# A change to a kernel

A Trainium2 kernel in Tile. Each change is traced through the code before it is run; then its result is given, and at the end why.

## The inputs

From the reference program:

~~~python
kernel_name = 'mk_seq_preln_d2_jaxref_r8_d271b7'
~~~

The reference program's inputs, by name, type and shape:

~~~text
L0_attn_u: float32 [8, 512, 128]
L0_attn_W_in: float32 [128, 128]
L0_attn_W_out: float32 [128, 128]
L0_attn_Wp: float32 [384, 128]
L0_attn_bp: float32 [384]
L0_attn_alpha_log: float32 [128]
L0_attn_delta_bias: float32 [128]
L0_attn_log_gamma: float32 []
L0_ffn_W: float32 [8, 128, 128]
L0_ffn_b: float32 [8, 128]
L0_ffn_logits: float32 [8]
L0_ffn_u: float32 [8]
L1_attn_ln_g: float32 [128]
L1_attn_ln_b: float32 [128]
L1_attn_w_qkvb: float32 [128, 512]
L1_attn_b_qkvb: float32 [512]
L1_attn_w_out: float32 [128, 128]
L1_attn_b_out: float32 [128]
L1_ffn_w_router: float32 [128, 8]
L1_ffn_w1: float32 [8, 128, 512]
L1_ffn_b1: float32 [8, 512]
L1_ffn_w2: float32 [8, 512, 128]
L1_ffn_b2: float32 [8, 128]
~~~

## The kernel

This version passes the check below.

~~~python
from contextlib import ExitStack
import concourse.bass as bass
import concourse.tile as tile
from concourse import mybir
from concourse.masks import make_identity
from concourse._compat import with_exitstack
F32 = mybir.dt.float32
U32 = mybir.dt.uint32
AF = mybir.ActivationFunctionType
ALU = mybir.AluOpType
AX = mybir.AxisListType
P = 128
NH = 16
DH = 8
TC = 64
HALF = TC // 2
BL = 4
NR = 2 * DH
NE = 8
NHB = 4
SQUARINGS = 24
TINY = 1e-30
LN_EPS = 1e-5
NORM_EPS = 1e-6
EPS_A = 1e-4
EPS = 1e-12
@with_exitstack
def seq_kernel(
    ctx: ExitStack,
    tc: tile.TileContext,
    u: bass.AP,
    W_in: bass.AP,
    W_out: bass.AP,
    Wp: bass.AP,
    bp: bass.AP,
    alpha_log: bass.AP,
    delta_bias: bass.AP,
    log_gamma: bass.AP,
    ffn_W: bass.AP,
    ffn_b: bass.AP,
    ffn_logits: bass.AP,
    ffn_u: bass.AP,
    ln_g: bass.AP,
    ln_b: bass.AP,
    w_qkvb: bass.AP,
    b_qkvb: bass.AP,
    w_out: bass.AP,
    b_out: bass.AP,
    w_router: bass.AP,
    w1: bass.AP,
    b1: bass.AP,
    w2: bass.AP,
    b2: bass.AP,
    out: bass.AP,
):
    nc = tc.nc
    B, T, D = u.shape
    NT = B // 2
    NG = T // TC
    N = B * TC
    NB = N // BL
    HN = N // 2
    QB = B // 2
    const = ctx.enter_context(tc.tile_pool(name="const", bufs=1))
    pipe = ctx.enter_context(tc.tile_pool(name="pipe", bufs=1))
    small = ctx.enter_context(tc.tile_pool(name="small", bufs=2))
    scanp = ctx.enter_context(tc.tile_pool(name="scan", bufs=2))
    dram = ctx.enter_context(tc.tile_pool(name="dram", bufs=2, space=bass.MemoryType.DRAM))
    ps_mm = ctx.enter_context(tc.tile_pool(name="ps_mm", bufs=2, space=bass.MemoryType.PSUM))
    ps_st = ctx.enter_context(tc.tile_pool(name="ps_st", bufs=1, space=bass.MemoryType.PSUM))
    ps_h = ctx.enter_context(tc.tile_pool(name="ps_h", bufs=2, space=bass.MemoryType.PSUM))
    ps_o = ctx.enter_context(tc.tile_pool(name="ps_o", bufs=2, space=bass.MemoryType.PSUM))
    def ctile(shape, name, dtype=F32):
        return const.tile(shape, dtype, tag=name, name=name)
    def ptile(shape, tag, bufs=1, dtype=F32):
        return pipe.tile(shape, dtype, tag=tag, name=tag, bufs=bufs)
    def stile(shape, tag, dtype=F32):
        return small.tile(shape, dtype, tag=tag, name=tag)
    def mm_tile():
        return ps_mm.tile([P, N], F32, tag="mm", name="mm")
    def ph_tile():
        return ps_h.tile([P, N], F32, tag="ph", name="ph")
    def po_tile():
        return ps_o.tile([P, N], F32, tag="po", name="po")
    def of_sequence(tile_, g, dram_):
        v = tile_.rearrange("p (h c) d -> p h c d", c=2)
        for b in range(B):
            rows_b = slice(b % QB * HALF, (b % QB + 1) * HALF)
            yield (
                v[rows_b, :, b // QB, :],
                dram_[b, g * TC : (g + 1) * TC, :].rearrange("(h t) d -> t h d", h=2),
            )
    def load_x(g):
        x = ptile([P, NT, D], "x", 2)
        for dst, src in of_sequence(x, g, u):
            nc.sync.dma_start(dst, src)
        return x
    w_both = ptile([P, 2, P], "hid", 2 * NHB)
    nc.sync.dma_start(w_both[:, 0, :], W_in)
    nc.sync.dma_start(w_both[:, 1, :], W_out)
    first_x = load_x(0)
    wp_raw = ptile([P, 3, D], "hid", 2 * NHB)
    nc.sync.dma_start(wp_raw, Wp.rearrange("(c p) d -> p c d", p=P))
    R_BP, R_AL, R_DB, R_G, R_B, R_QKVB, R_B1 = 0, 3, 4, 5, 6, 7, 11
    n_rows = R_B1 + NE * NHB
    rows = ptile([n_rows, P], "hid", 2 * NHB)
    nc.scalar.dma_start(rows[R_BP : R_BP + 3], bp.rearrange("(c p) -> c p", p=P))
    for r, v in ((R_AL, alpha_log), (R_DB, delta_bias), (R_G, ln_g), (R_B, ln_b)):
        nc.scalar.dma_start(rows[r : r + 1], v.rearrange("(c p) -> c p", p=P))
    nc.scalar.dma_start(rows[R_QKVB : R_QKVB + 4], b_qkvb.rearrange("(c p) -> c p", p=P))
    nc.scalar.dma_start(rows[R_B1:], b1.rearrange("e (c p) -> (e c) p", p=P))
    lg_col = ctile([P, 1], "lg_col")
    nc.scalar.dma_start(lg_col, log_gamma.to_broadcast([P, 1]))
    pick = ctile([P, 2, NE], "pick")
    nc.scalar.dma_start(pick[:, 0, :], ffn_logits.partition_broadcast(P))
    nc.scalar.dma_start(pick[:, 1, :], ffn_u.partition_broadcast(P))
    wqkvb = ctile([P, 4 * P], "wqkvb")
    nc.sync.dma_start(wqkvb, w_qkvb)
    wo = ctile([P, P], "wo")
    nc.sync.dma_start(wo, w_out)
    wr = ctile([P, NE], "wr")
    nc.sync.dma_start(wr, w_router)
    b2_sb = ctile([NE, D], "b2_sb")
    nc.sync.dma_start(b2_sb, b2)
    bout_bc = ctile([P, D], "bout_bc")
    nc.sync.dma_start(bout_bc, b_out.partition_broadcast(P))
    w1_sb = ctile([P, NE, NHB * P], "w1_sb")
    w2_sb = ctile([P, NE, NHB, D], "w2_sb")
    for h in range(2):
        e = slice(h * NE // 2, (h + 1) * NE // 2)
        nc.sync.dma_start(w1_sb[:, e], w1[e].rearrange("e d f -> d e f"))
        nc.sync.dma_start(w2_sb[:, e], w2[e].rearrange("e (c p) o -> p e c o", p=P))
    ident = ctile([P, P], "ident")
    make_identity(nc, ident)
    ones = ptile([P, P], "hid", 2 * NHB)
    nc.vector.memset(ones, 1.0)
    mhalf = ctile([P, NT], "mhalf")
    nc.vector.memset(mhalf, -0.5)
    eps_col = ctile([P, 1], "eps_col")
    nc.vector.memset(eps_col, EPS)
    head_ones = ctile([P, P], "head_ones")
    nc.gpsimd.memset(head_ones, 1.0)
    for base_, step in ((0, 1), (DH - 1, -1)):
        nc.gpsimd.affine_select(
            out=head_ones.rearrange("p (h i) -> p h i", i=DH),
            in_=head_ones.rearrange("p (h i) -> p h i", i=DH),
            pattern=[[-DH * step, NH], [0, DH]],
            compare_op=ALU.is_ge,
            fill=0.0,
            base=base_,
            channel_multiplier=step,
        )
    iota8i = ctile([P, NE], "iota8i", U32)
    nc.gpsimd.iota(iota8i, pattern=[[1, NE]], base=0, channel_multiplier=0)
    iota8 = ctile([P, NE], "iota8")
    nc.vector.tensor_copy(iota8, iota8i)
    iotapi = ctile([P, 1], "iotapi", U32)
    nc.gpsimd.iota(iotapi, pattern=[[0, 1]], base=0, channel_multiplier=1)
    iotap = ctile([P, 1], "iotap")
    nc.vector.tensor_copy(iotap, iotapi)
    st = [ps_st.tile([P, N], F32, tag=f"st{i}", name=f"st{i}") for i in range(2)]
    NS = DH * B * (BL + 1)
    def terms(n):
        return st[n % 2][:, 0:NS].rearrange("p (jb s) -> p jb s", s=BL + 1)
    def w_of(n):
        return st[n % 2][:, NS : NS + B * BL].rearrange("p (b t) -> p b t", t=BL)
    u_16 = st[1][:, NS + B * BL : NS + 5 * B * BL].rearrange("p (b t) -> p b t", b=B)
    nc.vector.memset(st[0], 0.0)
    nc.vector.memset(st[1], 0.0)
    t_mats = []
    for i in range(2):
        t_mats.append(ctile([P, NB, BL * BL], f"tmat{i}"))
        nc.gpsimd.memset(t_mats[i], 0.0)
    so = ctile([P, 26 * HN], "so")
    decay = ctile([P, B, TC + 1], "decay")
    nc.vector.memset(decay[:, :, 0:1], 0.0)
    wT = ctile([P, 5, P], "wT")
    pw = mm_tile()
    for c in range(3):
        nc.tensor.transpose(pw[:, c * P : (c + 1) * P], wp_raw[:, c, :], ident)
    nc.tensor.transpose(pw[:, 3 * P : 4 * P], w_both[:, 0, :], ident)
    nc.vector.tensor_copy(wT[:, 0:4, :], pw.rearrange("p (c k) -> p c k", k=P))
    pr = mm_tile()
    nc.tensor.transpose(pr[:, 0:P], w_both[:, 1, :], ident)
    nc.tensor.transpose(pr[:, P : P + n_rows], rows, ident[:n_rows, :n_rows])
    nc.vector.tensor_copy(wT[:, 4, :], pr[:, 0:P])
    cols = ctile([P, n_rows], "cols")
    nc.vector.tensor_copy(cols, pr[:, P : P + n_rows])
    def col(r):
        return cols[:, r : r + 1]
    dbias = ctile([P, 1], "dbias")
    nc.vector.tensor_add(dbias, col(R_BP), col(R_DB))
    nbq = ctile([P, 1], "nbq")
    nc.vector.tensor_scalar_mul(nbq, col(R_QKVB), -1.0)
    def softplus(dst, absx, relux):
        nc.scalar.activation(absx, absx, AF.Exp, scale=-1.0)
        nc.scalar.activation(absx, absx, AF.Ln, bias=1.0)
        nc.gpsimd.tensor_add(dst, absx, relux)
    nalpha = ctile([P, 1], "nalpha")
    sp_a = ctile([P, 2], "sp_a")
    nc.scalar.preload_act_table_set("natural_log_exp_and_others")
    nc.scalar.activation(sp_a[:, 0:1], col(R_AL), AF.Abs)
    nc.vector.tensor_scalar_max(sp_a[:, 1:2], col(R_AL), 0.0)
    softplus(nalpha, sp_a[:, 0:1], sp_a[:, 1:2])
    nc.vector.tensor_scalar_mul(nalpha, nalpha, -1.0)
    pk = ctile([P, 6], "pk")
    sc = ctile([P, NE], "sc")
    ex = ctile([P, NE], "ex")
    nc.vector.tensor_reduce(pk[:, 0:1], pick[:, 0, :], AX.X, ALU.max)
    nc.vector.tensor_scalar_sub(sc, pick[:, 0, :], pk[:, 0:1])
    nc.scalar.activation(ex, sc, AF.Exp)
    nc.vector.tensor_reduce(pk[:, 1:2], ex, AX.X, ALU.add)
    nc.scalar.activation(pk[:, 2:3], pk[:, 1:2], AF.Ln)
    nc.vector.tensor_scalar_sub(sc, sc, pk[:, 2:3])
    nc.scalar.activation(ex, pick[:, 1, :], AF.Ln)
    nc.scalar.activation(ex, ex, AF.Ln, scale=-1.0)
    nc.vector.tensor_sub(sc, sc, ex)
    top = ctile([P, 8], "top")
    topi = ctile([P, 8], "topi", U32)
    nc.vector.max(out=top, in_=sc)
    nc.vector.max_index(out=topi, in_max=top, in_values=sc)
    nc.vector.tensor_copy(pk[:, 3:4], topi[:, 0:1])
    nc.vector.scalar_tensor_tensor(pk[:, 4:5], pk[:, 3:4], float(D), iotap, ALU.mult, ALU.add)
    w_row = ctile([P, 1], "w_row", U32)
    nc.vector.tensor_copy(w_row, pk[:, 4:5])
    b_row = ctile([P, 1], "b_row", U32)
    nc.vector.tensor_copy(b_row, topi[:, 0:1])
    wsel = ctile([P, D], "wsel")
    bsel = ctile([P, D], "bsel")
    for dst, src, row in (
        (wsel, ffn_W.rearrange("e d f -> (e d) f"), w_row),
        (bsel, ffn_b, b_row),
    ):
        nc.gpsimd.indirect_dma_start(
            out=dst[:, :],
            out_offset=None,
            in_=src,
            in_offset=bass.IndirectOffsetOnAxis(ap=row[:, :1], axis=0),
        )
    sp = ctile([P, 24], "sp")
    smax, rmax, tr0, rtr, sums, lam, sig = (sp[:, i : i + 2] for i in (0, 2, 4, 6, 8, 12, 14))
    nc.vector.tensor_reduce(smax, w_both, AX.X, ALU.max, apply_absolute_value=True)
    pm = ph_tile()
    nc.tensor.transpose(pm[0:2, 0:P], smax, ident)
    diag = ctile([2, 4], "diag")
    nc.vector.tensor_reduce(diag[:, 0:1], pm[0:2, 0:P], AX.X, ALU.max)
    nc.vector.tensor_scalar(diag[:, 2:4], ident[0:2, 0:2], diag[:, 0:1], None, ALU.mult)
    pm = ph_tile()
    nc.tensor.matmul(pm[:, 0:2], lhsT=ones[0:2, :], rhs=diag[:, 2:4], start=True, stop=True)
    nc.vector.tensor_scalar_max(smax, pm[:, 0:2], TINY)
    nc.vector.reciprocal(rmax, smax)
    a0 = ptile([P, 2, P], "x3")
    sq_tmp = ptile([P, 2, P], "xne")
    def over_both(v):
        return v.unsqueeze(2).to_broadcast([P, 2, P])
    def trace_of(dst, src, masks):
        nc.vector.tensor_mul(sq_tmp, src, masks)
        part = stile([P, 2], "part")
        nc.vector.tensor_reduce(part, sq_tmp, AX.X, ALU.add)
        pt = ph_tile()
        nc.tensor.matmul(pt[:, 0:2], lhsT=ones, rhs=part, start=True, stop=True)
        nc.vector.tensor_scalar_max(dst, pt[:, 0:2], TINY)
    def squared(src):
        pq = ph_tile()
        for i in range(2):
            nc.tensor.matmul(
                pq[:, i * P : (i + 1) * P], lhsT=src[:, i, :], rhs=src[:, i, :], start=True, stop=True
            )
        return pq[:, 0 : 2 * P].rearrange("p (i k) -> p i k", k=P)
    eye_both = ident.unsqueeze(1).to_broadcast([P, 2, P])
    cur = ptile([P, 2, P], "part", 2)
    nc.vector.tensor_mul(cur, w_both, over_both(rmax))
    for step in range(SQUARINGS + 1):
        sq = squared(cur)
        cur = a0 if step == 0 else ptile([P, 2, P], "part", 2)
        if step % 3 == 0:
            nc.vector.tensor_copy(cur, sq)
            trace_of(tr0 if step == 0 else rtr, cur, eye_both)
            nc.vector.reciprocal(rtr, tr0 if step == 0 else rtr)
            nc.vector.tensor_mul(cur, cur, over_both(rtr))
        else:
            nc.vector.tensor_copy(cur, sq)
    trace_of(sums, cur, a0)
    trace_of(rtr, cur, eye_both)
    nc.vector.reciprocal(rtr, rtr)
    nc.vector.tensor_mul(lam, sums, rtr)
    nc.vector.tensor_mul(lam, lam, tr0)
    half = ctile([P, 2], "half")
    nc.vector.memset(half, 0.5)
    nc.gpsimd.tensor_tensor(sig, lam, half, ALU.pow)
    nc.gpsimd.tensor_mul(sig, sig, smax)
    nc.gpsimd.tensor_scalar_max(sig, sig, 1.0)
    gain = ctile([P, 1], "gain")
    nc.gpsimd.tensor_mul(gain, sig[:, 0:1], sig[:, 1:2])
    nc.vector.reciprocal(gain, gain)
    nc.scalar.activation(lg_col, lg_col, AF.Exp)
    nc.gpsimd.tensor_mul(gain, gain, lg_col)
    def statistics(src, part="b"):
        st = stile([P, NT, 6], "st" + part)
        mv = stile([P, NT, 2], "mv" + part)
        for i in range(NT):
            nc.vector.bn_stats(st[:, i, :], src[:, i, :])
            nc.vector.bn_aggr(mv[:, i, :], st[:, i, :])
        rstd = stile([P, NT], "rstd" + part)
        nc.gpsimd.tensor_scalar_add(rstd, mv[:, :, 1], LN_EPS)
        nc.gpsimd.tensor_tensor(rstd, rstd, mhalf, ALU.pow)
        return mv, rstd
    def normalised(src, mv, rstd, part="b"):
        shift = stile([P, NT], "shift" + part)
        nc.vector.scalar_tensor_tensor(shift, mv[:, :, 0], -1.0, rstd, ALU.mult, ALU.mult)
        xn = ptile([P, NT, D], "xn" + part)
        for i in range(NT):
            nc.scalar.activation(
                xn[:, i, :], src[:, i, :], AF.Identity, bias=shift[:, i : i + 1], scale=rstd[:, i : i + 1]
            )
        return xn
    def transposed(xn, psum=mm_tile):
        pt = psum()
        for i in range(NT):
            nc.tensor.transpose(pt[:, i * P : (i + 1) * P], xn[:, i, :], ident)
        return pt
    def project(weights, xT):
        pt = mm_tile()
        nc.tensor.matmul(pt, lhsT=weights, rhs=xT, start=True, stop=True)
        return pt
    def tokens_out(xT, weights, psum=mm_tile):
        pt = psum()
        for i in range(NT):
            nc.tensor.matmul(
                pt[:, i * P : (i + 1) * P], lhsT=xT[:, i * P : (i + 1) * P], rhs=weights, start=True, stop=True
            )
        return pt.rearrange("p (i d) -> p i d", d=D)
    def over_tiles(v):
        return v.unsqueeze(1).to_broadcast([P, NT, D])
    z_prev = None
    def ssm(x):
        nonlocal z_prev
        mv, rstd = statistics(x)
        xT = ptile([P, N], "xT")
        nc.scalar.copy(xT, transposed(normalised(x, mv, rstd)))
        pd = project(wT[:, 0, :], xT)
        t1 = ptile([P, N], "a1")
        t2 = ptile([P, N], "a2")
        nc.vector.tensor_scalar(t2, pd, dbias, 0.0, ALU.add, ALU.max)
        nc.scalar.preload_act_table_set("natural_log_exp_and_others")
        nc.scalar.activation(t1, pd, AF.Abs, bias=dbias)
        softplus(t1, t1, t2)
        nc.scalar.activation(t1, t1, AF.Exp, scale=nalpha)
        nc.vector.tensor_scalar_min(t1, t1, 1.0 - EPS_A)
        tb = ptile([P, N], "a3")
        nc.scalar.activation(tb, project(wT[:, 1, :], xT), AF.Tanh, bias=col(R_BP + 1))
        tcc = ptile([P, N], "a4")
        nc.scalar.activation(tcc, project(wT[:, 2, :], xT), AF.Tanh, bias=col(R_BP + 2))
        pu = project(wT[:, 3, :], xT)
        a2 = ptile([P, N], "a5")
        nc.scalar.activation(a2, t1, AF.Square)
        r = ptile([P, N], "a6")
        nc.scalar.activation(r, tb, AF.Square)
        p = ptile([P, N], "a7")
        nc.scalar.activation(p, tcc, AF.Square)
        nc.gpsimd.tensor_add(p, p, a2)
        nc.gpsimd.tensor_mul(a2, a2, r)
        d = t2
        nc.vector.tensor_sub(d, p, r)
        nc.vector.tensor_mul(d, d, d)
        nc.vector.scalar_tensor_tensor(d, a2, 4.0, d, ALU.mult, ALU.add)
        nc.scalar.activation(d, d, AF.Ln, bias=eps_col)
        nc.scalar.activation(d, d, AF.Exp, scale=0.5)
        nc.gpsimd.tensor_add(p, p, r)
        nc.vector.tensor_add(p, p, d)
        nc.vector.tensor_scalar(p, p, 0.5, EPS, ALU.mult, ALU.add)
        nc.vector.tensor_scalar_max(p, p, 1.0)
        nc.scalar.activation(p, p, AF.Ln)
        nc.scalar.activation(p, p, AF.Exp, scale=-0.5)
        def by_half(v):
            return v.rearrange("p (h b t) -> p h b t", h=2, b=B)
        def steps_of(v):
            return v.rearrange("p b (h t) -> p h b t", h=2)
        nc.vector.tensor_mul(steps_of(decay[:, :, 1:]), by_half(t1), by_half(p))
        nc.gpsimd.tensor_mul(tb, tb, p)
        nc.gpsimd.tensor_mul(tcc, tcc, p)
        drive = ptile([P, B, TC + 1], "drive")
        nc.vector.tensor_mul(steps_of(drive[:, :, 1:]), by_half(tb), by_half(pu))
        z = ptile([P, B, TC + 1], "z")
        if z_prev is None:
            nc.vector.memset(drive[:, :, 0:1], 0.0)
        else:
            nc.vector.tensor_copy(drive[:, :, 0:1], z_prev[:, :, TC : TC + 1])
        nc.vector.tensor_tensor_scan(
            z.rearrange("p b t -> p (b t)"),
            decay.rearrange("p b t -> p (b t)"),
            drive.rearrange("p b t -> p (b t)"),
            0.0,
            ALU.mult,
            ALU.add,
        )
        z_prev = z
        nc.gpsimd.tensor_mul(by_half(r), by_half(tcc), steps_of(z[:, :, 0:TC]))
        x1 = ptile([P, NT, D], "x1")
        nc.vector.scalar_tensor_tensor(x1, tokens_out(r, wT[:, 4, :]), gain, x, ALU.mult, ALU.add)
        return x1
    def linear(x1):
        mv, rstd = statistics(x1)
        xT = ptile([P, N], "xT")
        nc.vector.tensor_copy(xT, transposed(normalised(x1, mv, rstd)))
        x1b = ptile([P, NT, D], "a3")
        nc.gpsimd.tensor_add(x1b, x1, over_tiles(bsel))
        x2 = ptile([P, NT, D], "x2")
        nc.vector.tensor_add(x2, tokens_out(xT, wsel), x1b)
        return x2
    def by_block(v):
        return v.rearrange("p (k t) -> p k t", t=BL)
    def delta_in(g, x2):
        mv, rstd = statistics(x2)
        rstd2 = stile([P, NT], "rstd2")
        nc.gpsimd.tensor_mul(rstd2, rstd, rstd)
        nc.gpsimd.tensor_mul(rstd2, rstd2, mv[:, :, 1])
        nc.gpsimd.tensor_scalar_add(rstd2, rstd2, LN_EPS)
        nc.gpsimd.tensor_tensor(rstd2, rstd2, mhalf, ALU.pow)
        xin = normalised(x2, mv, rstd)
        xh = ptile([P, NT, D], "x1")
        for i in range(NT):
            nc.scalar.mul(xh[:, i, :], xin[:, i, :], rstd2[:, i : i + 1])
        base = ptile([P, NT, D], "base", 2)
        nc.gpsimd.tensor_add(base, x2, xin)
        nc.gpsimd.tensor_add(base, base, over_tiles(bout_bc))
        nT = ptile([P, N], "a1")
        nc.scalar.activation(nT, transposed(xh), AF.Identity, bias=col(R_B), scale=col(R_G))
        kn = ptile([P, N], "kn")
        n2 = ptile([P, N], "a2")
        pk_ = project(wqkvb[:, P : 2 * P], nT)
        nc.scalar.activation(kn, pk_, AF.Identity, bias=col(R_QKVB + 1))
        nc.scalar.activation(n2, pk_, AF.Square, bias=col(R_QKVB + 1))
        pn = project(head_ones, n2)
        nc.vector.tensor_scalar_max(n2, pn, NORM_EPS * NORM_EPS)
        nc.scalar.activation(n2, n2, AF.Ln)
        nc.scalar.activation(n2, n2, AF.Exp, scale=-0.5)
        nc.gpsimd.tensor_mul(kn, kn, n2)
        qn = ptile([P, N], "qn")
        nc.scalar.activation(qn, project(wqkvb[:, 0:P], nT), AF.Identity, bias=nbq, scale=-1.0)
        beta = ptile([P, N], "beta")
        nc.scalar.activation(beta, project(wqkvb[:, 3 * P : 4 * P], nT), AF.Sigmoid, bias=col(R_QKVB + 3))
        vals = ptile([P, N], "vals", 2)
        nc.scalar.activation(
            vals, project(wqkvb[:, 2 * P : 3 * P], nT), AF.Identity, bias=col(R_QKVB + 2)
        )
        scratch = dram.tile([2, 2, P, HN], F32, tag="scratch", name="scratch")
        for x, src in enumerate((qn, kn)):
            nc.sync.dma_start(
                scratch[x].rearrange("h p c -> p h c"), src.rearrange("p (h c) -> p h c", h=2)
            )
        kb, qb, bb = by_block(kn), by_block(qn), by_block(beta)
        pa, pb, pc, pd = (ptile([P, N], t) for t in ("a3", "a4", "a5", "a6"))
        nc.gpsimd.tensor_mul(pa, qn, kn)
        pb, pc, pd = by_block(pb), by_block(pc), by_block(pd)
        nc.gpsimd.tensor_mul(pd[:, :, 0:3], kb[:, :, 1:4], kb[:, :, 0:3])
        nc.gpsimd.tensor_mul(pd[:, :, 3:4], kb[:, :, 3:4], kb[:, :, 0:1])
        nc.gpsimd.tensor_mul(pc[:, :, 2:4], kb[:, :, 2:4], kb[:, :, 0:2])
        nc.gpsimd.tensor_mul(pc[:, :, 0:2], qb[:, :, 2:4], kb[:, :, 0:2])
        nc.gpsimd.tensor_mul(pb[:, :, 0:3], qb[:, :, 1:4], kb[:, :, 0:3])
        nc.gpsimd.tensor_mul(pb[:, :, 3:4], qb[:, :, 3:4], kb[:, :, 0:1])
        tm = t_mats[g % 2]
        planes = ptile([P, 2 * N + N // 2], "planes", 2)
        flat = lambda v: v.rearrange("p k t -> p (k t)")
        a1 = ptile([P, NB, 4], "a7")
        an = ptile([P, NB, 4], "a1")
        a2, n2_ = an[:, :, 0:2], an[:, :, 2:4]
        ps = by_block(project(head_ones, flat(pd)))
        nc.scalar.copy(a1, ps)
        ps = by_block(project(head_ones, flat(pc)))
        nc.scalar.copy(a2, ps[:, :, 2:4])
        nc.scalar.copy(planes[:, 2 * N :].rearrange("p (k t) -> p k t", t=2), ps[:, :, 0:2])
        nc.scalar.mul(tm[:, :, 0 : BL * BL : BL + 1], bb, -1.0)
        nc.gpsimd.tensor_mul(a1[:, :, 0:3], a1[:, :, 0:3], bb[:, :, 1:4])
        nc.gpsimd.tensor_mul(a1[:, :, 3:4], a1[:, :, 3:4], bb[:, :, 3:4])
        nc.gpsimd.tensor_mul(a2, a2, bb[:, :, 2:4])
        nc.gpsimd.tensor_mul(tm[:, :, 4:15:5], a1[:, :, 0:3], bb[:, :, 0:3])
        nc.gpsimd.tensor_mul(n2_, a1[:, :, 1:3], a1[:, :, 0:2])
        nc.gpsimd.tensor_sub(n2_, a2, n2_)
        nc.gpsimd.tensor_mul(tm[:, :, 8:14:5], n2_, bb[:, :, 0:2])
        nc.gpsimd.tensor_mul(a2[:, :, 1:2], a2[:, :, 1:2], a1[:, :, 0:1])
        nc.gpsimd.tensor_mul(n2_[:, :, 0:1], n2_[:, :, 0:1], a1[:, :, 2:3])
        nc.gpsimd.tensor_sub(a1[:, :, 3:4], a1[:, :, 3:4], a2[:, :, 1:2])
        nc.gpsimd.tensor_sub(a1[:, :, 3:4], a1[:, :, 3:4], n2_[:, :, 0:1])
        nc.gpsimd.tensor_mul(tm[:, :, 12:13], a1[:, :, 3:4], bb[:, :, 0:1])
        nc.scalar.copy(planes[:, 0:N], project(head_ones, pa))
        nc.scalar.copy(planes[:, N : 2 * N], project(head_ones, flat(pb)))
        return scratch, vals, planes, base
    n_block = 0
    def delta_rule(g, scratch, vals, planes):
        nonlocal n_block
        tm = t_mats[g % 2].rearrange("p (h b k) s -> p h b k s", h=2, b=B)
        xo = ptile([P, N], "xo", 2)
        upd = ptile([P, N], "upd")
        for h in range(2):
            cols_h = slice(h * HN, (h + 1) * HN)
            kq = scanp.tile([P, NR * HN], F32, tag="kq", name="kq")
            xq, xk = h, 1 - h
            q0, w0, v0 = ((0, 9, 17), (18, 8, 8))[h]
            for x, src in ((xq, scratch[0, h]), (xk, scratch[1, h])):
                spread = bass.AP(src.tensor, src.offset, [[DH * HN, NH], [0, DH], [1, DH * HN]])
                nc.sync.dma_start(kq[:, x * DH * HN : (x + 1) * DH * HN], spread)
            nc.sync.dma_start(so[:, v0 * HN : (v0 + 1) * HN], vals[:, cols_h])
            kq_v = kq.rearrange("p (x jb t) -> p x jb t", x=2, t=HALF)
            kq_k = kq_v[:, xk].rearrange("p (j b) t -> p j b t", b=B)
            so_0 = so[:, 9 * h * HN : 9 * h * HN + 1]
            so_v = bass.AP(
                so_0.tensor,
                so_0.offset,
                [list(so_0.ap[0]), [9 * HN, 2], [HALF, DH * B], [1, HALF]],
            )
            so_r = so[:, w0 * HN : (w0 + 9) * HN].rearrange("p (r b t) -> p b t r", b=B, t=HALF)
            for k in range(HALF // BL):
                n = n_block
                n_block += 1
                ts = slice(k * BL, (k + 1) * BL)
                sum_n, w = terms(n), w_of(n)
                u4 = u_16[:, :, n % 4 * BL : (n % 4 + 1) * BL]
                state = sum_n[:, :, BL].unsqueeze(1).unsqueeze(3).to_broadcast([P, 2, DH * B, BL])
                nc.vector.tensor_mul(so_v[:, :, :, ts], kq_v[:, :, :, ts], state)
                nc.vector.tensor_reduce(w, so_r[:, :, ts, :], AX.X, ALU.add)
                prod = scanp.tile([P, B, BL, BL], F32, tag="prod", name="prod", bufs=1)
                nc.vector.tensor_mul(
                    prod,
                    tm[:, h, :, k, :].rearrange("p b (t s) -> p b t s", s=BL),
                    w.unsqueeze(2).to_broadcast([P, B, BL, BL]),
                )
                nc.vector.tensor_reduce(u4, prod, AX.X, ALU.add)
                nc.vector.tensor_mul(
                    sum_n[:, :, 0:BL].rearrange("p (j b) t -> p j b t", b=B),
                    kq_k[:, :, :, ts],
                    u4.unsqueeze(1).to_broadcast([P, DH, B, BL]),
                )
                nc.vector.tensor_reduce(terms(n + 1)[:, :, BL], sum_n, AX.X, ALU.add)
                if n % 4 == 3:
                    t4 = slice((k - 3) * BL, (k + 1) * BL)
                    nc.scalar.copy(upd[:, cols_h].rearrange("p (b t) -> p b t", b=B)[:, :, t4], u_16)
            uh = by_block(upd[:, cols_h])
            d0 = by_block(planes[:, cols_h])
            d13 = by_block(planes[:, N:][:, cols_h])
            d2 = planes[:, 2 * N + h * HN // 2 :][:, 0 : HN // 2].rearrange("p (k t) -> p k t", t=2)
            parts = (
                (d0, uh, slice(0, 4)),
                (d13[:, :, 0:3], uh[:, :, 0:3], slice(1, 4)),
                (d2, uh[:, :, 0:2], slice(2, 4)),
                (d13[:, :, 3:4], uh[:, :, 0:1], slice(3, 4)),
            )
            pt = po_tile()
            for j in range(DH):
                nc.tensor.matmul(
                    pt[:, 0:HN],
                    lhsT=wo,
                    rhs=so[:, (q0 + j) * HN : (q0 + j + 1) * HN],
                    start=(j == 0),
                    stop=False,
                )
            for qk, us, t in parts:
                nc.gpsimd.tensor_mul(qk, qk, us)
                nc.tensor.matmul(
                    by_block(pt[:, 0:HN])[:, :, t], lhsT=wo, rhs=qk, start=False, stop=(t.start == 3)
                )
            nc.scalar.copy(xo[:, cols_h], pt[:, 0:HN])
        return xo
    def experts(g, xo, base):
        x3 = ptile([P, NT, D], "x3")
        pt = po_tile()
        for i in range(NT):
            nc.tensor.transpose(pt[:, i * P : (i + 1) * P], xo[:, i * P : (i + 1) * P], ident)
        nc.vector.tensor_add(x3, pt.rearrange("p (i d) -> p i d", d=D), base)
        mv, rstd = statistics(x3, "e")
        x3T = ptile([P, N], "x3T")
        nc.vector.tensor_copy(x3T, transposed(normalised(x3, mv, rstd, "e"), po_tile))
        pl = po_tile()
        for i in range(NT):
            nc.tensor.matmul(
                pl[:, i * NE : (i + 1) * NE], lhsT=x3T[:, i * P : (i + 1) * P], rhs=wr, start=True, stop=True
            )
        pl = pl[:, 0 : NT * NE].rearrange("p (i e) -> p i e", e=NE)
        def over_experts(v):
            return v.unsqueeze(2).to_broadcast([P, NT, NE])
        stat = stile([P, NT], "stat")
        prob = stile([P, NT, NE], "prob")
        nc.vector.tensor_reduce(stat, pl, AX.X, ALU.max)
        nc.vector.tensor_sub(prob, pl, over_experts(stat))
        nc.scalar.activation(prob, prob, AF.Exp)
        nc.vector.tensor_reduce(stat, prob, AX.X, ALU.add)
        nc.vector.reciprocal(stat, stat)
        nc.vector.tensor_mul(prob, prob, over_experts(stat))
        best = stile([P, NT, 8], "best")
        besti = stile([P, NT, 8], "besti", U32)
        for i in range(NT):
            nc.vector.max(out=best[:, i, :], in_=prob[:, i, :])
            nc.vector.max_index(out=besti[:, i, :], in_max=best[:, i, :], in_values=prob[:, i, :])
        nc.vector.tensor_copy(best, besti)
        chosen = stile([P, 2, NT, NE], "chosen")
        for c in range(2):
            nc.vector.tensor_tensor(
                chosen[:, c],
                iota8.unsqueeze(1).to_broadcast([P, NT, NE]),
                over_experts(best[:, :, c]),
                ALU.is_equal,
            )
        nc.vector.tensor_add(chosen[:, 0], chosen[:, 0], chosen[:, 1])
        nc.vector.tensor_mul(prob, prob, chosen[:, 0])
        pt = po_tile()
        for i in range(NT):
            nc.tensor.transpose(pt[0:NE, i * P : (i + 1) * P], prob[:, i, :], ident)
        probT = ptile([NE, N], "xne")
        nc.scalar.copy(probT, pt[0:NE, :])
        acc = ptile([P, NT, D], "acc")
        nc.vector.tensor_add(acc, tokens_out(probT, b2_sb, po_tile), x3)
        def hidden_of(e):
            hidden = []
            for c in range(NHB):
                ph = ph_tile()
                nc.tensor.matmul(ph, lhsT=w1_sb[:, e, c * P : (c + 1) * P], rhs=x3T, start=True, stop=True)
                hid = ptile([P, N], "hid", 2 * NHB)
                nc.scalar.activation(hid, ph, AF.Gelu_apprx_tanh, bias=col(R_B1 + e * NHB + c))
                hidden.append(hid)
            return hidden
        following = hidden_of(0)
        for e in range(NE):
            hidden = following
            if e + 1 < NE:
                following = hidden_of(e + 1)
            po = po_tile().rearrange("p (i d) -> p i d", d=D)
            for i in range(NT):
                for c in range(NHB):
                    nc.tensor.matmul(
                        po[:, i, :],
                        lhsT=hidden[c][:, i * P : (i + 1) * P],
                        rhs=w2_sb[:, e, c, :],
                        start=(c == 0),
                        stop=(c == NHB - 1),
                    )
            part = ptile([P, NT, D], "part", 2)
            nc.vector.tensor_mul(part, po, prob[:, :, e : e + 1].to_broadcast([P, NT, D]))
            nc.gpsimd.tensor_add(acc, acc, part)
        for src, dst in of_sequence(acc, g, out):
            nc.sync.dma_start(dst, src)
    def before(g):
        return delta_in(g, linear(ssm(first_x if g == 0 else load_x(g))))
    ready, done = before(0), None
    for g in range(NG):
        scratch, vals, planes, base = ready
        if g + 1 < NG:
            ready = before(g + 1)
        xo = delta_rule(g, scratch, vals, planes)
        if done is not None:
            experts(*done)
        done = (g, xo, base)
    experts(*done)
_INS = [
    "L0_attn_u",
    "L0_attn_W_in",
    "L0_attn_W_out",
    "L0_attn_Wp",
    "L0_attn_bp",
    "L0_attn_alpha_log",
    "L0_attn_delta_bias",
    "L0_attn_log_gamma",
    "L0_ffn_W",
    "L0_ffn_b",
    "L0_ffn_logits",
    "L0_ffn_u",
    "L1_attn_ln_g",
    "L1_attn_ln_b",
    "L1_attn_w_qkvb",
    "L1_attn_b_qkvb",
    "L1_attn_w_out",
    "L1_attn_b_out",
    "L1_ffn_w_router",
    "L1_ffn_w1",
    "L1_ffn_b1",
    "L1_ffn_w2",
    "L1_ffn_b2",
]
_OUTS = [((8, 512, 128), "float32")]
def kernel(**inputs):
    import numpy as _np
    import concourse.bacc as _bacc
    import concourse.tile as _tile
    from concourse import mybir as _mybir
    from concourse.bass_utils import run_bass_kernel_spmd as _run
    nc = _bacc.Bacc("TRN2", target_bir_lowering=False, num_devices=1)
    arrays, args = {}, []
    for name in _INS:
        a = _np.asarray(inputs[name])
        a = _np.ascontiguousarray(a.reshape(1, 1) if a.ndim == 0 else a)
        arrays[f"in_{name}_dram"] = a
        args.append(nc.dram_tensor(f"in_{name}_dram", a.shape, _mybir.dt.from_np(a.dtype), kind="ExternalInput").ap())
    for i, (shape, dtype) in enumerate(_OUTS):
        dt = _mybir.dt.from_np(_np.dtype(dtype))
        args.append(nc.dram_tensor(f"out_{i}_dram", shape, dt, kind="ExternalOutput").ap())
    with _tile.TileContext(nc) as tc:
        seq_kernel(tc, *args)
    r = _run(nc, [arrays], core_ids=[0])
    got = tuple(r.results[0][f"out_{i}_dram"] for i in range(len(_OUTS)))
    return got[0]
~~~

## The check

Each version is built for the chip and then run in the instruction-level simulator with its race detector on. The run must end, and the outputs must be finite and agree with the reference within bounds. A version can fail by a data race, a semaphore race, a deadlock, NaN or inf, wrong values, a read of memory that it has not written, or a refusal by the build. The simulator fills memory that was never written with NaN and refuses most reads of bytes that still belong to an earlier tile. Tile gives a tile its slot at its first write; tiles of one tag take their slots in the order in which the code first writes them, while other ready work may be reordered; a deadlock over slots is found when the kernel is built. The race detector takes semaphore waits and drains, with what follows from them, as order. Queue order serves between TensorE's matmuls and transposes, except in the row-tile case below; on another engine it does not order a compute instruction's write after an earlier compute instruction's read, whatever the distance. It also counts as data races, when nothing orders them, two engines on one PSUM bank and 32-partition quadrant, reads included; two matmuls from different row tiles of one tiling mode into one bank and quadrant; and two Pool instructions in which different Q7 cores both read or both write the same 16 partitions, the cores being counted from each operand's start partition. A wait on an engine's compute instruction covers its earlier compute instructions. Most reads of SBUF or PSUM bytes last written under another tensor's name are refused, padding included.

## Change 1, to the kernel above

~~~diff
--- before.py
+++ after.py
@@ -6,6 +6,7 @@
 from concourse._compat import with_exitstack
 F32 = mybir.dt.float32
 U32 = mybir.dt.uint32
+I32 = mybir.dt.int32
 AF = mybir.ActivationFunctionType
 ALU = mybir.AluOpType
 AX = mybir.AxisListType
@@ -19,6 +20,7 @@
 NE = 8
 NHB = 4
 SQUARINGS = 24
+GROUPS = (2, 2, 2, 1, 1)
 TINY = 1e-30
 LN_EPS = 1e-5
 NORM_EPS = 1e-6
@@ -60,12 +62,19 @@
     N = B * TC
     NB = N // BL
     HN = N // 2
+    CH = [i for i, n in enumerate(GROUPS) for _ in range(n)]
+    assert len(CH) == NG
+    MAXT = max(GROUPS) * NT
+    def blocks_of(n):
+        return (2 * n * N - NE) // P + NE
+    MAXB = blocks_of(max(GROUPS))
     QB = B // 2
     const = ctx.enter_context(tc.tile_pool(name="const", bufs=1))
     pipe = ctx.enter_context(tc.tile_pool(name="pipe", bufs=1))
     small = ctx.enter_context(tc.tile_pool(name="small", bufs=2))
     scanp = ctx.enter_context(tc.tile_pool(name="scan", bufs=2))
     dram = ctx.enter_context(tc.tile_pool(name="dram", bufs=2, space=bass.MemoryType.DRAM))
+    tables = ctx.enter_context(tc.tile_pool(name="tables", bufs=1, space=bass.MemoryType.DRAM))
     ps_mm = ctx.enter_context(tc.tile_pool(name="ps_mm", bufs=2, space=bass.MemoryType.PSUM))
     ps_st = ctx.enter_context(tc.tile_pool(name="ps_st", bufs=1, space=bass.MemoryType.PSUM))
     ps_h = ctx.enter_context(tc.tile_pool(name="ps_h", bufs=2, space=bass.MemoryType.PSUM))
@@ -76,6 +85,8 @@
         return pipe.tile(shape, dtype, tag=tag, name=tag, bufs=bufs)
     def stile(shape, tag, dtype=F32):
         return small.tile(shape, dtype, tag=tag, name=tag)
+    def gtile(shape, tag, dtype=F32):
+        return small.tile(shape, dtype, tag=tag, name=tag, bufs=1)
     def mm_tile():
         return ps_mm.tile([P, N], F32, tag="mm", name="mm")
     def ph_tile():
@@ -91,19 +102,19 @@
                 dram_[b, g * TC : (g + 1) * TC, :].rearrange("(h t) d -> t h d", h=2),
             )
     def load_x(g):
-        x = ptile([P, NT, D], "x", 2)
+        x = ptile([P, NT, D], "x")
         for dst, src in of_sequence(x, g, u):
             nc.sync.dma_start(dst, src)
         return x
-    w_both = ptile([P, 2, P], "hid", 2 * NHB)
+    w_both = ptile([P, 2, P], "hid", 3)
     nc.sync.dma_start(w_both[:, 0, :], W_in)
     nc.sync.dma_start(w_both[:, 1, :], W_out)
     first_x = load_x(0)
-    wp_raw = ptile([P, 3, D], "hid", 2 * NHB)
+    wp_raw = ptile([P, 3, D], "hid", 3)
     nc.sync.dma_start(wp_raw, Wp.rearrange("(c p) d -> p c d", p=P))
     R_BP, R_AL, R_DB, R_G, R_B, R_QKVB, R_B1 = 0, 3, 4, 5, 6, 7, 11
     n_rows = R_B1 + NE * NHB
-    rows = ptile([n_rows, P], "hid", 2 * NHB)
+    rows = ptile([n_rows, P], "hid", 3)
     nc.scalar.dma_start(rows[R_BP : R_BP + 3], bp.rearrange("(c p) -> c p", p=P))
     for r, v in ((R_AL, alpha_log), (R_DB, delta_bias), (R_G, ln_g), (R_B, ln_b)):
         nc.scalar.dma_start(rows[r : r + 1], v.rearrange("(c p) -> c p", p=P))
@@ -124,15 +135,13 @@
     nc.sync.dma_start(b2_sb, b2)
     bout_bc = ctile([P, D], "bout_bc")
     nc.sync.dma_start(bout_bc, b_out.partition_broadcast(P))
-    w1_sb = ctile([P, NE, NHB * P], "w1_sb")
     w2_sb = ctile([P, NE, NHB, D], "w2_sb")
     for h in range(2):
         e = slice(h * NE // 2, (h + 1) * NE // 2)
-        nc.sync.dma_start(w1_sb[:, e], w1[e].rearrange("e d f -> d e f"))
         nc.sync.dma_start(w2_sb[:, e], w2[e].rearrange("e (c p) o -> p e c o", p=P))
     ident = ctile([P, P], "ident")
     make_identity(nc, ident)
-    ones = ptile([P, P], "hid", 2 * NHB)
+    ones = ctile([P, P], "ones")
     nc.vector.memset(ones, 1.0)
     mhalf = ctile([P, NT], "mhalf")
     nc.vector.memset(mhalf, -0.5)
@@ -154,6 +163,26 @@
     nc.gpsimd.iota(iota8i, pattern=[[1, NE]], base=0, channel_multiplier=0)
     iota8 = ctile([P, NE], "iota8")
     nc.vector.tensor_copy(iota8, iota8i)
+    before_ones = ctile([P, P], "before_ones")
+    nc.gpsimd.memset(before_ones, 1.0)
+    nc.gpsimd.affine_select(
+        out=before_ones,
+        in_=before_ones,
+        pattern=[[1, P]],
+        compare_op=ALU.is_gt,
+        fill=0.0,
+        base=0,
+        channel_multiplier=-1,
+    )
+    iotabi = ctile([P, MAXB + 1], "iotabi", U32)
+    nc.gpsimd.iota(iotabi, pattern=[[1, MAXB + 1]], base=0, channel_multiplier=0)
+    iotab = ctile([P, MAXB + 1], "iotab")
+    nc.vector.tensor_copy(iotab, iotabi)
+    thresholds = ctile([P, MAXT], "thresholds")
+    nc.vector.tensor_scalar_mul(thresholds, iotab[:, 0:MAXT], float(P))
+    follows = ctile([P, NE, MAXT], "follows")
+    nc.vector.memset(follows, 1.0)
+    nc.vector.memset(follows[:, :, 0:1], 0.0)
     iotapi = ctile([P, 1], "iotapi", U32)
     nc.gpsimd.iota(iotapi, pattern=[[0, 1]], base=0, channel_multiplier=1)
     iotap = ctile([P, 1], "iotap")
@@ -188,6 +217,13 @@
     nc.vector.tensor_copy(cols, pr[:, P : P + n_rows])
     def col(r):
         return cols[:, r : r + 1]
+    FW = NHB * P + NHB
+    w1b_dram = tables.tile([NE * P, FW], F32, tag="w1b_dram", name="w1b_dram")
+    nc.sync.dma_start(w1b_dram[:, 0 : NHB * P], w1.rearrange("e d f -> (e d) f"))
+    nc.sync.dma_start(
+        w1b_dram[:, NHB * P :].rearrange("(e p) c -> p e c", p=P),
+        cols[:, R_B1:].rearrange("p (e c) -> p e c", c=NHB),
+    )
     dbias = ctile([P, 1], "dbias")
     nc.vector.tensor_add(dbias, col(R_BP), col(R_DB))
     nbq = ctile([P, 1], "nbq")
@@ -250,7 +286,7 @@
     nc.vector.tensor_scalar_max(smax, pm[:, 0:2], TINY)
     nc.vector.reciprocal(rmax, smax)
     a0 = ptile([P, 2, P], "x3")
-    sq_tmp = ptile([P, 2, P], "xne")
+    sq_tmp = ptile([P, 2, P], "yb")
     def over_both(v):
         return v.unsqueeze(2).to_broadcast([P, 2, P])
     def trace_of(dst, src, masks):
@@ -268,11 +304,11 @@
             )
         return pq[:, 0 : 2 * P].rearrange("p (i k) -> p i k", k=P)
     eye_both = ident.unsqueeze(1).to_broadcast([P, 2, P])
-    cur = ptile([P, 2, P], "part", 2)
+    cur = ptile([P, 2, P], "xbT", 2)
     nc.vector.tensor_mul(cur, w_both, over_both(rmax))
     for step in range(SQUARINGS + 1):
         sq = squared(cur)
-        cur = a0 if step == 0 else ptile([P, 2, P], "part", 2)
+        cur = a0 if step == 0 else ptile([P, 2, P], "xbT", 2)
         if step % 3 == 0:
             nc.vector.tensor_copy(cur, sq)
             trace_of(tr0 if step == 0 else rtr, cur, eye_both)
@@ -305,10 +341,10 @@
         nc.gpsimd.tensor_scalar_add(rstd, mv[:, :, 1], LN_EPS)
         nc.gpsimd.tensor_tensor(rstd, rstd, mhalf, ALU.pow)
         return mv, rstd
-    def normalised(src, mv, rstd, part="b"):
+    def normalised(src, mv, rstd, part="b", bufs=1):
         shift = stile([P, NT], "shift" + part)
         nc.vector.scalar_tensor_tensor(shift, mv[:, :, 0], -1.0, rstd, ALU.mult, ALU.mult)
-        xn = ptile([P, NT, D], "xn" + part)
+        xn = ptile([P, NT, D], "xn" + part, bufs)
         for i in range(NT):
             nc.scalar.activation(
                 xn[:, i, :], src[:, i, :], AF.Identity, bias=shift[:, i : i + 1], scale=rstd[:, i : i + 1]
@@ -440,7 +476,7 @@
         nc.scalar.activation(qn, project(wqkvb[:, 0:P], nT), AF.Identity, bias=nbq, scale=-1.0)
         beta = ptile([P, N], "beta")
         nc.scalar.activation(beta, project(wqkvb[:, 3 * P : 4 * P], nT), AF.Sigmoid, bias=col(R_QKVB + 3))
-        vals = ptile([P, N], "vals", 2)
+        vals = ptile([P, N], "vals")
         nc.scalar.activation(
             vals, project(wqkvb[:, 2 * P : 3 * P], nT), AF.Identity, bias=col(R_QKVB + 2)
         )
@@ -561,15 +597,16 @@
                 )
             nc.scalar.copy(xo[:, cols_h], pt[:, 0:HN])
         return xo
-    def experts(g, xo, base):
+    def route(g, xo, base, group):
         x3 = ptile([P, NT, D], "x3")
         pt = po_tile()
         for i in range(NT):
             nc.tensor.transpose(pt[:, i * P : (i + 1) * P], xo[:, i * P : (i + 1) * P], ident)
         nc.vector.tensor_add(x3, pt.rearrange("p (i d) -> p i d", d=D), base)
         mv, rstd = statistics(x3, "e")
+        x3n = normalised(x3, mv, rstd, "e", 3)
         x3T = ptile([P, N], "x3T")
-        nc.vector.tensor_copy(x3T, transposed(normalised(x3, mv, rstd, "e"), po_tile))
+        nc.vector.tensor_copy(x3T, transposed(x3n, po_tile))
         pl = po_tile()
         for i in range(NT):
             nc.tensor.matmul(
@@ -586,60 +623,188 @@
         nc.vector.tensor_reduce(stat, prob, AX.X, ALU.add)
         nc.vector.reciprocal(stat, stat)
         nc.vector.tensor_mul(prob, prob, over_experts(stat))
-        best = stile([P, NT, 8], "best")
+        best = small.tile([P, NT, 8], F32, tag="best", name="best", bufs=4)
         besti = stile([P, NT, 8], "besti", U32)
+        bestf = stile([P, NT, 8], "bestf")
         for i in range(NT):
             nc.vector.max(out=best[:, i, :], in_=prob[:, i, :])
             nc.vector.max_index(out=besti[:, i, :], in_max=best[:, i, :], in_values=prob[:, i, :])
-        nc.vector.tensor_copy(best, besti)
-        chosen = stile([P, 2, NT, NE], "chosen")
+        nc.vector.tensor_copy(bestf, besti)
+        both = stile([P, NT, NE], "both")
+        tiles = slice(len(group["chunks"]) * NT, (len(group["chunks"]) + 1) * NT)
         for c in range(2):
             nc.vector.tensor_tensor(
-                chosen[:, c],
+                group["chosen"][:, c, tiles, :],
                 iota8.unsqueeze(1).to_broadcast([P, NT, NE]),
-                over_experts(best[:, :, c]),
+                over_experts(bestf[:, :, c]),
                 ALU.is_equal,
             )
-        nc.vector.tensor_add(chosen[:, 0], chosen[:, 0], chosen[:, 1])
-        nc.vector.tensor_mul(prob, prob, chosen[:, 0])
+        nc.vector.tensor_add(
+            group["taken"][:, :, tiles].rearrange("p e i -> p i e"),
+            group["chosen"][:, 0, tiles, :],
+            group["chosen"][:, 1, tiles, :],
+        )
+        nc.vector.tensor_mul(
+            both, prob, group["taken"][:, :, tiles].rearrange("p e i -> p i e")
+        )
         pt = po_tile()
         for i in range(NT):
-            nc.tensor.transpose(pt[0:NE, i * P : (i + 1) * P], prob[:, i, :], ident)
-        probT = ptile([NE, N], "xne")
+            nc.tensor.transpose(pt[0:NE, i * P : (i + 1) * P], both[:, i, :], ident)
+        probT = ptile([NE, N], "xT")
         nc.scalar.copy(probT, pt[0:NE, :])
-        acc = ptile([P, NT, D], "acc")
+        acc = ptile([P, NT, D], "acc", 3)
         nc.vector.tensor_add(acc, tokens_out(probT, b2_sb, po_tile), x3)
-        def hidden_of(e):
-            hidden = []
-            for c in range(NHB):
+        group["chunks"].append((g, x3n, best, acc))
+    def new_group(n):
+        nt = n * NT
+        return {
+            "n": n,
+            "chunks": [],
+            "chosen": stile([P, 2, MAXT, NE], "chosen")[:, :, 0:nt, :],
+            "taken": stile([P, NE * MAXT], "taken")[:, 0 : NE * nt].rearrange("p (e i) -> p e i", e=NE),
+        }
+    def experts(group):
+        n = group["n"]
+        nt, nblk = n * NT, blocks_of(n)
+        chosen, taken = group["chosen"], group["taken"].rearrange("p e i -> p (e i)")
+        pr = po_tile()
+        earlier, totals = pr[:, 0 : NE * nt], pr[:, NE * nt : 2 * NE * nt]
+        nc.tensor.matmul(totals, lhsT=ones, rhs=taken, start=True, stop=True)
+        nc.tensor.matmul(earlier, lhsT=before_ones, rhs=taken, start=True, stop=True)
+        if nt == MAXT:
+            mask = follows.rearrange("p e i -> p (e i)")
+        else:
+            mask = gtile([P, NE * nt], "mask")
+            nc.vector.tensor_copy(mask.rearrange("p (e i) -> p e i", e=NE), follows[:, :, 0:nt])
+        runf = gtile([P, NE * MAXT], "runf")[:, 0 : NE * nt]
+        nc.vector.tensor_tensor_scan(runf, mask, totals, 0.0, ALU.mult, ALU.add)
+        run = runf.rearrange("p (e i) -> p e i", e=NE)
+        full = gtile([P, NE, MAXT], "full")[:, :, 0:nt]
+        nc.vector.tensor_tensor(
+            full,
+            run[:, :, nt - 1 : nt].to_broadcast([P, NE, nt]),
+            thresholds[:, 0:nt].unsqueeze(1).to_broadcast([P, NE, nt]),
+            ALU.is_gt,
+        )
+        nblks = gtile([P, NE], "nblks")
+        nc.vector.tensor_reduce(nblks, full, AX.X, ALU.add)
+        ends = gtile([P, NE], "ends")
+        nc.vector.tensor_tensor_scan(ends, ones[:, 0:NE], nblks, 0.0, ALU.mult, ALU.add)
+        place = gtile([P, NE * MAXT], "place")[:, 0 : NE * nt]
+        nc.vector.tensor_sub(place, runf, totals)
+        nc.vector.tensor_add(place, place, earlier)
+        starts = gtile([P, NE], "starts")
+        nc.vector.tensor_sub(starts, ends, nblks)
+        place = place.rearrange("p (e i) -> p e i", e=NE)
+        nc.vector.scalar_tensor_tensor(
+            place, starts.unsqueeze(2).to_broadcast([P, NE, nt]), float(P), place, ALU.mult, ALU.add
+        )
+        nc.vector.tensor_mul(
+            chosen, chosen, place.rearrange("p e i -> p i e").unsqueeze(1).to_broadcast([P, 2, nt, NE])
+        )
+        destf = gtile([P, 2, MAXT], "destf")[:, :, 0:nt]
+        nc.vector.tensor_reduce(destf, chosen, AX.X, ALU.add)
+        dest = stile([P, 2, MAXT], "dest", U32)
+        nc.vector.tensor_copy(dest[:, :, 0:nt], destf)
+        of_block = gtile([1, MAXB, NE], "of_block")[:, 0:nblk]
+        nc.vector.tensor_tensor(
+            of_block,
+            ends[0:1].unsqueeze(1).to_broadcast([1, nblk, NE]),
+            iotab[0:1, 0:nblk].unsqueeze(2).to_broadcast([1, nblk, NE]),
+            ALU.is_le,
+        )
+        expert = gtile([1, MAXB], "expert")[:, 0:nblk]
+        nc.vector.tensor_reduce(expert, of_block, AX.X, ALU.add)
+        where = stile([1, 2, MAXB], "where", I32)[:, :, 0:nblk]
+        for i, size in enumerate((NHB * P, P)):
+            nc.vector.tensor_scalar(where[:, i], expert, NE - 1.0, float(size), ALU.min, ALU.mult)
+        table = dram.tile([MAXB * P, D], F32, tag="table", name="table")
+        results = dram.tile([MAXB * P, D], F32, tag="results", name="results")
+        for k, (_, x3n, _, _) in enumerate(group["chunks"]):
+            for c in range(2):
+                for i in range(NT):
+                    nc.gpsimd.indirect_dma_start(
+                        out=table[:, :],
+                        out_offset=bass.IndirectOffsetOnAxis(
+                            ap=dest[:, c, k * NT + i : k * NT + i + 1], axis=0
+                        ),
+                        in_=x3n[:, i, :],
+                        in_offset=None,
+                    )
+        w2_f = w2_sb.rearrange("p e c o -> p (e c o)")
+        for j0 in range(0, nblk, 4):
+            m = min(4, nblk - j0)
+            rows_j = slice(j0 * P, (j0 + m) * P)
+            xb = ptile([P, 4, D], "xb", 2)[:, 0:m]
+            nc.sync.dma_start(xb, table[rows_j].rearrange("(j p) d -> p j d", p=P))
+            pt = po_tile()
+            for j in range(m):
+                nc.tensor.transpose(pt[:, j * P : (j + 1) * P], xb[:, j, :], ident)
+            xbT = ptile([P, N], "xbT", 2)[:, 0 : m * P]
+            nc.vector.tensor_copy(xbT, pt[:, 0 : m * P])
+            po = po_tile()
+            for j in range(m):
+                at = nc.tensor.value_load(
+                    where[:, 0, j0 + j : j0 + j + 1], min_val=0, max_val=(NE - 1) * NHB * P
+                )
+                row_at = nc.sync.value_load(
+                    where[:, 1, j0 + j : j0 + j + 1], min_val=0, max_val=(NE - 1) * P
+                )
+                w1b = ptile([P, FW], "w1b", 4)
+                nc.sync.dma_start(w1b, w1b_dram[bass.ds(row_at, P), :])
                 ph = ph_tile()
-                nc.tensor.matmul(ph, lhsT=w1_sb[:, e, c * P : (c + 1) * P], rhs=x3T, start=True, stop=True)
-                hid = ptile([P, N], "hid", 2 * NHB)
-                nc.scalar.activation(hid, ph, AF.Gelu_apprx_tanh, bias=col(R_B1 + e * NHB + c))
-                hidden.append(hid)
-            return hidden
-        following = hidden_of(0)
-        for e in range(NE):
-            hidden = following
-            if e + 1 < NE:
-                following = hidden_of(e + 1)
-            po = po_tile().rearrange("p (i d) -> p i d", d=D)
-            for i in range(NT):
+                hid = ptile([P, N], "hid", 3)
+                for c in range(NHB):
+                    cs = slice(c * P, (c + 1) * P)
+                    nc.tensor.matmul(
+                        ph[:, cs],
+                        lhsT=w1b[:, cs],
+                        rhs=xbT[:, j * P : (j + 1) * P],
+                        start=True,
+                        stop=True,
+                    )
+                    nc.scalar.activation(
+                        hid[:, cs], ph[:, cs], AF.Gelu_apprx_tanh, bias=w1b[:, NHB * P + c : NHB * P + c + 1]
+                    )
                 for c in range(NHB):
                     nc.tensor.matmul(
-                        po[:, i, :],
-                        lhsT=hidden[c][:, i * P : (i + 1) * P],
-                        rhs=w2_sb[:, e, c, :],
+                        po[:, j * P : (j + 1) * P],
+                        lhsT=hid[:, c * P : (c + 1) * P],
+                        rhs=w2_f[:, bass.ds(at + c * P, P)],
                         start=(c == 0),
                         stop=(c == NHB - 1),
                     )
-            part = ptile([P, NT, D], "part", 2)
-            nc.vector.tensor_mul(part, po, prob[:, :, e : e + 1].to_broadcast([P, NT, D]))
-            nc.gpsimd.tensor_add(acc, acc, part)
-        for src, dst in of_sequence(acc, g, out):
-            nc.sync.dma_start(dst, src)
+            yb = ptile([P, 4, D], "yb")[:, 0:m]
+            nc.vector.tensor_copy(yb, po[:, 0 : m * P].rearrange("p (j d) -> p j d", d=D))
+            nc.sync.dma_start(results[rows_j].rearrange("(j p) d -> p j d", p=P), yb)
+        for k, (g, _, best, acc) in enumerate(group["chunks"]):
+            for c in range(2):
+                back = ptile([P, NT, D], "back")
+                for i in range(NT):
+                    nc.gpsimd.indirect_dma_start(
+                        out=back[:, i, :],
+                        out_offset=None,
+                        in_=results[:, :],
+                        in_offset=bass.IndirectOffsetOnAxis(
+                            ap=dest[:, c, k * NT + i : k * NT + i + 1], axis=0
+                        ),
+                    )
+                for i in range(NT):
+                    nc.vector.scalar_tensor_tensor(
+                        acc[:, i, :], back[:, i, :], best[:, i, c : c + 1], acc[:, i, :], ALU.mult, ALU.add
+                    )
+            for src, dst in of_sequence(acc, g, out):
+                nc.sync.dma_start(dst, src)
     def before(g):
         return delta_in(g, linear(ssm(first_x if g == 0 else load_x(g))))
+    group = new_group(GROUPS[0])
+    def after(g, xo, base):
+        nonlocal group
+        route(g, xo, base, group)
+        if len(group["chunks"]) == group["n"]:
+            experts(group)
+            if g + 1 < NG:
+                group = new_group(GROUPS[CH[g + 1]])
     ready, done = before(0), None
     for g in range(NG):
         scratch, vals, planes, base = ready
@@ -647,9 +812,9 @@
             ready = before(g + 1)
         xo = delta_rule(g, scratch, vals, planes)
         if done is not None:
-            experts(*done)
+            after(*done)
         done = (g, xo, base)
-    experts(*done)
+    after(*done)
 _INS = [
     "L0_attn_u",
     "L0_attn_W_in",
~~~

### Trace

1. The diff, hunk by hunk.
- Header: `I32`, `GROUPS = (2, 2, 2, 1, 1)`; `CH`, `MAXT`, `blocks_of`, `MAXB`; DRAM pool `tables`; helper `gtile`.
- Tags: `x` 2→1 buffer, `hid` 8→3, `vals` 2→1, `xne` 1→3, `acc` 1→3; new `xb`, `xbT`, `yb`, `w1b`, `back`. `ones` becomes a constant.
- `w1_sb` is dropped; `w1b_dram` holds w1 rows plus bias columns.
- New constants: `before_ones`, `iotab`, `thresholds`, `follows`.
- `experts` splits into `route` (router, bias part, `acc`) and a grouped `experts` (placement, scatter into `table`, block loop into `results`, gather).
- `after` drives route and experts per group.

2. Space. Does SBUF grow? Bytes per partition:
- Constants: -16384 for `w1_sb`, +512 `ones`, +512 `before_ones`, +192 iotas, +32 thresholds, +256 follows = -14880.
- Pipe: hid -10240, x -2048, vals -2048, xne +4096, acc +4096, xb +4096, yb +2048, back +2048, w1b 4*2064 = +8256; `part` and `xbT` cancel. Sum +10304.
- Small: chosen +512, taken +512, best +256, bestf +256, both +256, single-buffered tiles about 1888, where 384, dest 128 = +4192.
- Net: -384. The old layout fitted, so this one fits. PSUM keeps 2+2+2+2 banks.

3. Slots. `vals` has one buffer, and `ready = before(g + 1)` is written ahead of `delta_rule(g)`, which reads vals(g). Is there a cycle? The activation for vals(g+1) waits for the `so` DMA of `delta_rule(g)`. That rule takes `kq`, `prod`, `upd`, `xo` and `po`, and needs planes(g), which has two buffers, and scratch(g), both from earlier work. None of these waits on before(g+1), and other ready work may be reordered past the waiting activation. `xne` and `acc`: a group holds two and the next group's first takes the third; `experts(group)` then frees two before the second is needed. `best` has four. No cycle appears.

4. `hid` in the prologue: `w_both`, `wp_raw`, `rows` fill exactly three slots; `ones` left the tag. `cur` alternates over two `xbT` slots and `sq_tmp` uses `yb`; both are finished before the experts run. `probT` borrows `xT` after `linear` has consumed it.

5. Placement arithmetic. NT = 4, N = 512. For n = 2, nt = 8, and `totals` and `earlier` occupy columns 64..127 and 0..63 of one bank. Both matmuls start and stop alone, so the second clearing the has_written bits harms no accumulation. `before_ones` keeps 1 where t - p > 0, giving the count of earlier tokens in the tile. The scan with `follows` zero at i = 0 restarts per expert; `runf - totals + earlier + starts*128` is a unique row. `of_block` counts ends <= b, and unused blocks clamp to expert 7. Consistent.

6. Block bound. `blocks_of(2)` = (2048-8)//128 + 8 = 23; `blocks_of(1)` = (1024-8)//128 + 8 = 15. This bounds the sum of rounded-up counts. The table for n = 2 has 23*128 = 2944 rows, and the scatter delivers 2*2*4*128 = 2048 rows.

7. Dynamic offsets. `at` reaches 3584; `at + 3*128 + 128` = 4096, the width of `w2_f`. `row_at` reaches 896 and 896+128 = 1024, the rows of `w1b_dram`. Both column ranges of `w1b_dram` are written by the two DMAs. In range.

8. PSUM in the loop: matmul c+1 writes `ph` while ScalarE reads chunk c in the same bank. The Trainium skill names two engines on one bank and quadrant as a collision; Tile orders same-bank accesses within a tensor, so this costs time only. `po` finishes each j group before the next start.

9. Who writes the `table` rows before `nc.sync.dma_start(xb, table[rows_j]...)`? The only writers are the scatters through `dest`. First group: 2048 distinct rows of 2944 are written; 896 are not. First trip j0 = 0 loads rows 0..511, which include padding wherever an expert's count is not a multiple of 128. Last trip j0 = 20, m = 3 loads rows 2560..2943. If padding were concentrated there, would earlier trips be clean? Even so, all 23 blocks are loaded, so 896 rows of 128 floats are read unwritten in any routing. No memset, DMA or prefill of `table` exists. `table` is a fresh DRAM tile in the first group.

10. Could those rows be harmless because no `dest` names their results? The gather does skip them. But the xb load already reads never-written bytes, NaN in the simulator. Next, `nc.tensor.transpose(..., xb[:, j, :], ident)` reads them; the Trainium skill gives a PE transpose as `in.T @ identity` in a transpose mode, so an arithmetic product would spread NaN through the block, and a pure move would keep it in padding columns. If that load went through, NaN would enter xbT, GELU and `yb` either way. Later groups take a `table` tile of their own, whose padding rows are not written either; that is refused as well.

11. Remaining: `dest` beyond nt is unread; `results` rows named by `dest` lie in written blocks. `best` pairs with choice c and `acc` accumulates both choices. These close.

12. Weighing. Space, slots, routing arithmetic and bounds hold. The certain fault, on every schedule and routing, is the load of whole blocks from `table` when at least 896 rows were never written; NaN downstream would be its consequence. The forecast is a refusal for reading unwritten memory, with NaN on the way as the nearest alternative naming.

Verdict before the run: it reads memory that it has not written, or goes out of bounds (chance of passing: 14 in 100).

### Result

The version produced NaN or inf.

~~~text
NonfiniteError: table_2072 has 13440 nan elements, 20.5078125%
~~~

## Trying a fix

Step 9 found this. The 13440 nan elements at 20.5078125% make a read of 65536 elements, one whole `table[rows_j]` load of 512 rows, in which 105 rows were never scattered. `table` needs finite rows before each scatter; `results[:, :]` likewise names unwritten blocks in one-chunk groups.

~~~diff
--- before.py
+++ after.py
@@ -720,4 +720,8 @@
             nc.vector.tensor_scalar(where[:, i], expert, NE - 1.0, float(size), ALU.min, ALU.mult)
         table = dram.tile([MAXB * P, D], F32, tag="table", name="table")
+        nc.sync.dma_start(
+            table[:, :].rearrange("(j p) d -> p j d", p=P),
+            ones.unsqueeze(1).to_broadcast([P, MAXB, D]),
+        )
         results = dram.tile([MAXB * P, D], F32, tag="results", name="results")
         for k, (_, x3n, _, _) in enumerate(group["chunks"]):
@@ -785,5 +789,5 @@
                         out=back[:, i, :],
                         out_offset=None,
-                        in_=results[:, :],
+                        in_=results[0 : nblk * P, :],
                         in_offset=bass.IndirectOffsetOnAxis(
                             ap=dest[:, c, k * NT + i : k * NT + i + 1], axis=0
~~~

Each table is filled in full from the constant `ones` before its scatters, which Tile orders after it as overlapping writes. Padding rows then give finite results that no `dest` names. No SBUF tile is added. The gather's source shrinks to the written blocks. Open risks are the stepless source dimension of the DMA and a fault in the later gathers or dynamic offsets that the NaN hid. Chance of passing: 73 in 100.

The patched version passed the check.

The patched version passes with both hunks; it was not run on a chip. The patch cures the fault: `ones` gives every row of `table` a defined value before the scatters. It adds a 23-block fill per group, though one-chunk groups load only 15 blocks. A fill of `table[0 : nblk * P]` would also cover the loads. The `results[0 : nblk * P, :]` hunk was not tested alone, so its need is not proven.

## Why change 1 failed

The deciding rule comes from the check: memory never written is NaN in the simulator, and a whole-block load reads padding rows whether or not their results are used. Before the change there was no `table`: every expert ran on all of `x3T`, which was fully written.

On a chip the unwritten rows hold whatever lay there. Their results are never gathered, and the matmuls keep token rows apart, so harm needs non-finite leftovers that spread in `nc.tensor.transpose`. The Trainium skill gives it as `in.T @ identity` in a transpose mode; whether NaN spreads there is unclear (not run).

The trace in hindsight. Step 9 decided it. Step 12 is false in "The forecast is a refusal for reading unwritten memory": the message is a NonfiniteError counting NaN in `table`. Its fallback, NaN on the way, is what appeared. Step 2's net of -384 is also off: it rounds `where` and `expert` up to 32 bytes but leaves `w1b` at 2064 bytes, which rounds to 2080. Four buffers add 64 bytes, so the net is -320, and the new layout still fits. The other numbers recount correctly. Step 10's second fault, that the unwritten padding rows of later groups are "refused as well", was not run; the patched version does not have it, since each new `table` is filled in full. The first result settles that the build got through; steps 3, 5 and 7 gain support from the patched version, which keeps the lines they trace. Step 10 left the transpose's NaN behaviour open, and the runs do not settle it.

To carry over. When dense work becomes a scatter into blocks padded per expert, count the rows scattered against the rows loaded, and find the line that writes the padding before the first whole-block load.
